# A change to a kernel

A Trainium2 kernel in Tile. Each change is traced through the code before it is run; then its result is given, and at the end why.

## The inputs

From the reference program:

~~~python
kernel_name = 'mk_perceiver_d2_seqx_r8_276f8c'
~~~

The reference program's inputs, by name, type and shape:

~~~text
x: float32 [8, 64, 512]
ctx_4096: float32 [8, 1601, 512]
L0_xattn_Wq: float32 [512, 4096]
L0_xattn_bq: float32 [4096]
L0_xattn_Wkv: float32 [512, 2048]
L0_xattn_bkv: float32 [2048]
L0_xattn_Wo: float32 [4096, 512]
L0_xattn_bo: float32 [512]
L0_attn_W_in: float32 [2048, 512]
L0_attn_conv_w: float32 [1024, 4]
L0_attn_conv_b: float32 [1024]
L0_attn_W_x: float32 [64, 1024]
L0_attn_W_dt: float32 [1024, 32]
L0_attn_b_dt: float32 [1024]
L0_attn_A_log: float32 [1024, 16]
L0_attn_D: float32 [1024]
L0_attn_W_out: float32 [512, 1024]
L0_ffn_weight: float32 [512, 512]
L0_ffn_bias: float32 [512]
L1_attn_wq: float32 [512, 512]
L1_attn_wk: float32 [512, 512]
L1_attn_wv: float32 [512, 512]
L1_attn_wo: float32 [512, 512]
L1_ffn_w_gate: float32 [8, 170, 64]
L1_ffn_w_up: float32 [8, 170, 64]
L1_ffn_w_down: float32 [8, 64, 170]
~~~

## The kernel

This version passes the check below. Parts that the changes do not touch are left out, as marked.

~~~python
from contextlib import ExitStack
import concourse.bass as bass
import concourse.tile as tile
from concourse import bass_isa, mybir
from concourse.masks import make_identity
from concourse._compat import with_exitstack
FP = mybir.dt.float32
FR = mybir.dt.float32r
AF = mybir.ActivationFunctionType
ALU = mybir.AluOpType
AX = mybir.AxisListType
PSUM = bass.MemoryType.PSUM
DRAM = bass.MemoryType.DRAM
P = 128
D = 512
NC = 4
T = 64
LK = 1601
LP = 1602
NKV = 8
G = 4
NT = 13
TAIL = LK - 12 * P
BLK = [(0, 256), (256, 256), (512, 256), (768, 256), (1024, 256), (1280, 322)]
SPLITS = [[0, 1, 2], [3, 4, 5]]
DIN = 1024
NCH = 8
NST = 16
HO = 1360
H8 = 170
NDN = 11
ISC = 128.0 ** -0.5
LAST_STAGE = 6
WOB = 4
KVB, OB = 4, 1
BUFS = {"a2": 4, "lv": 3, "bc": 1, "xpad": 1, "b2": 6, "b4": 3, "w2": 4, "xr": 3}
BUFS_TAIL = {"a2": 6, "lv": 3, "du": 2, "bc": 2, "xpad": 4, "s4": 5, "da": 2, "kb": 2, "b2": 8, "b4": 3, "w2": 12, "xr": 3}
def tiles_of(split):
    out = []
    for k in SPLITS[split]:
        out += [2 * k, 2 * k + 1]
        if k == 5:
            out.append(12)
    return out
def rows_of(t):
    return TAIL if t == 12 else P
class Kernel:
    def __init__(self, ctx, tc, ins, out):
        self.ctx, self.tc, self.nc = ctx, tc, tc.nc
        self.i = ins
        self.out = out
        self.B = ins["x"].shape[0] // T
        self.n = 0
    def nm(self, s):
        self.n += 1
        return f"{s}_{self.n}"
    def sb(self, tag, shape, dt=FP, bufs=None, pool=None):
        if pool is None:
            pool, bufs = self.cp, bufs or self.bufs.get(tag)
        return pool.tile(shape, dt, name=self.nm(tag), tag=tag, bufs=bufs)
    def split(self, hi, lo, src, bias=None, eng=None):
        nc = self.nc
        eng = eng or nc.vector
        if bias is None:
            nc.scalar.copy(hi, src)
            eng.tensor_tensor(lo, src, hi.bitcast(FP), ALU.subtract)
        else:
            nc.scalar.activation(hi, src, AF.Identity, bias=bias)
            eng.scalar_tensor_tensor(lo, src, bias, hi.bitcast(FP), ALU.add, ALU.subtract)
    def rsqrt(self, out, v, eps, scale, pool, shape):
        nc = self.nc
        big = shape[1] > 1
        w = self.sb("a2" if big else "rsq_w", shape, pool=None if big else pool)
        t = self.sb("a2" if big else "rsq_t", shape, pool=None if big else pool)
        eps = eps[: shape[0]]
        nc.scalar.activation(w, v, AF.Ln, bias=eps, scale=scale)
        nc.scalar.activation(w, w, AF.Exp, scale=-0.5)
        if big:
            nc.vector.tensor_scalar(t, v, scale, eps, ALU.mult, ALU.add)
            nc.vector.tensor_tensor(t, t, w, ALU.mult)
        else:
            nc.vector.scalar_tensor_tensor(t, v, eps, w, ALU.add, ALU.mult)
        nc.vector.scalar_tensor_tensor(t, t, -0.5, w, ALU.mult, ALU.mult)
        nc.vector.scalar_tensor_tensor(out, t, 1.5, w, ALU.add, ALU.mult)
    def recip(self, out, w):
        nc = self.nc
        nc.scalar.activation(out, w, AF.Ln)
        nc.scalar.activation(out, out, AF.Exp, scale=-1.0)
        nc.vector.tensor_tensor(w, w, out, ALU.mult)
        nc.vector.scalar_tensor_tensor(out, w, 2.0, out, ALU.subtract, ALU.mult, reverse0=True)
    def layernorm(self, out, x, n, pool):
        nc = self.nc
        st = self.sb("ln_st", [P, 6], pool=pool)
        mv = self.sb("ln_mv", [P, 2], pool=pool)
        rs = self.sb("ln_rs", [P, 1], pool=pool)
        nc.vector.bn_stats(st[:n], x)
        nc.vector.bn_aggr(mv[:n], st[:n])
        self.rsqrt(rs[:n], mv[:n, 1:2], self.eps5, 1.0, pool, [n, 1])
        nc.vector.tensor_scalar(out, x, mv[:n, 0:1], rs[:n], ALU.subtract, ALU.mult)
    def consts(self):
        nc, i = self.nc, self.i
        c = self.ctx.enter_context(self.tc.tile_pool(name="const", bufs=1))
        self.c = c
        self.ident = c.tile([P, P], FP, name="ident")
        make_identity(nc, self.ident)
        self.eps5 = c.tile([P, 1], FP, name="eps5")
        nc.gpsimd.memset(self.eps5, 1e-5)
        self.eps6 = c.tile([P, 1], FP, name="eps6")
        nc.gpsimd.memset(self.eps6, 1e-6)
        def ld(name, shape):
            t = c.tile(shape, FP, name="c_" + name)
            nc.sync.dma_start(out=t, in_=i[name])
            return t
        self.bq = ld("bq", [P, 32])
        self.bk = ld("bk", [P, NKV])
        self.bv = ld("bv", [P, NKV])
    def consts2(self):
        nc, i = self.nc, self.i
        c = self.c
        def ld(name, shape):
            t = c.tile(shape, FP, name="c_" + name)
            nc.sync.dma_start(out=t, in_=i[name])
            return t
        self.cw = ld("conv_w", [P, NCH, 4])
        self.cb = ld("conv_b", [P, NCH])
        self.bdt = ld("b_dt", [P, NCH])
        alog = ld("A_log", [P, NCH, NST])
        self.Dp = ld("Dp", [P, NCH])
        self.sgn_in = ld("sgn_in", [P, NC, 8])
        self.sgn_dn = ld("sgn_dn", [P, NDN, 8])
        self.rot = ld("rot", [P, 3])
        self.causal = ld("causal", [P, T])
        self.hmask = ld("hmask", [P, 8])
        self.rblk = ld("rblk", [64, 64])
        self.rmean = ld("rmean", [64, 1])
        self.A = c.tile([P, NCH, NST], FP, name="c_A")
        nc.scalar.activation(self.A, alog, AF.Exp)
        nc.vector.tensor_scalar(self.A, self.A, -1.0, None, ALU.mult)
    def scratch(self):
        d = self.ctx.enter_context(self.tc.tile_pool(name="scr", bufs=1, space=DRAM))
        self.d = d
        def t(name, shape):
            return d.tile(shape, FP, name="d_" + name)
        B = self.B
        self.wk_s = [t(f"wk{k}", [P, 2, NC, P]) for k in range(NKV)]
        self.wv_s = [t(f"wv{k}", [P, 2, NC, 256]) for k in range(NKV // 2)]
        self.q_s = [t(f"q{k}", [B, P, 2, G, T]) for k in range(NKV)]
        self.wout_s = [t(f"wout{h}", [P, 2, D]) for h in range(NCH)]
        self.wat_s = [[t(f"wat{m}_{c}", [P, 2, D]) for c in range(NC)] for m in range(4)]
        self.ffn_s = [t(f"ffn{c}", [P, D]) for c in range(NC)]
        self.gu_s = [[t(f"gu{m}_{c}", [P, HO]) for c in range(NC)] for m in range(2)]
        self.dn_s = [t(f"dn{c}", [P, D]) for c in range(NDN)]
        self.bc_s = [t(f"bc{g}", [32, P]) for g in range(B // 2)]
    def q_ln(self, p):
        nc, i = self.nc, self.i
        self.qp = p
        NQ = self.B * T
        self.qT = p.tile([P, 2, NC, NQ], FR, name="q_lnT", bufs=1)
        for g in range((NQ + P - 1) // P):
# ... lines 160 to 163 left out
            self.layernorm(ln[:n], xt[:n], n, p)
            tp = self.acc()
            for c in range(NC):
                nc.tensor.transpose(tp[:, c * P : c * P + n], ln[:n, c * P : (c + 1) * P], self.ident[:n, :n])
            tpv = tp.rearrange("p (c t) -> p c t", t=P)[:, :, :n]
            self.split(self.qT[:, 0, :, g * P : g * P + n], self.qT[:, 1, :, g * P : g * P + n], tpv)
    def q_split(self, src, w):
        nc, p = self.nc, self.qp
        t = self.sb("q_w", [P, NC, w], pool=p, bufs=2)
        nc.sync.dma_start(out=t, in_=src)
        h = self.sb("q_wh", [P, 2, NC, w], FR, pool=p, bufs=2)
        self.split(h[:, 0], h[:, 1], t)
        return h
    def q_head(self, kv):
        nc, i, p = self.nc, self.i, self.qp
        NQ = self.B * T
        nc.sync.dma_start(out=self.wk_s[kv], in_=self.q_split(i["Wk"][kv], P).bitcast(FP))
        for gh in range(2):
            wh = self.q_split(i["Wq"][kv, :, :, gh * 256 : (gh + 1) * 256], 256)
            qt = [self.sb("q_t", [P, self.B, 2, T], FR, pool=p, bufs=3) for _ in range(2)]
            for g in range(2):
                ps = self.acc()
                k = 0
                for c in range(NC):
                    for a, b in ((0, 0), (0, 1), (1, 0)):
                        nc.tensor.matmul(
                            ps[:, :NQ], lhsT=wh[:, a, c, g * P : (g + 1) * P], rhs=self.qT[:, b, c, :], start=k == 0, stop=k == 11
                        )
                        k += 1
                psv = ps[:, :NQ].rearrange("p (b t) -> p b t", t=T)
                h = kv * G + gh * 2 + g
                self.split(qt[0][:, :, g, :], qt[1][:, :, g, :], psv, bias=self.bq[:, h : h + 1])
                yield 2.6
            for hl in range(2):
                nc.sync.dma_start(
                    out=self.q_s[kv][:, :, hl, 2 * gh : 2 * gh + 2].rearrange("b p g t -> p b (g t)"),
                    in_=qt[hl].rearrange("p b g t -> p b (g t)").bitcast(FP),
                )
        if kv % 2 == 0:
            nc.sync.dma_start(out=self.wv_s[kv // 2], in_=self.q_split(i["Wv"][kv // 2], 256).bitcast(FP))
    def x_ctx(self, b, k):
        nc = self.nc
        o, w = BLK[k]
        if k == 5:
            t = self.sb("cxt", [P, 2, NC, 322], FR, pool=self.xp, bufs=1)
        else:
            t = self.sb("cxb", [P, 2, NC, 256], FR, pool=self.xp, bufs=5)
            if k == 0:
                nc.gpsimd.memset(t.bitcast(FP), 0.0)
        for c in range(NC):
            st = self.sb("cst", [P, 322], pool=self.xp, bufs=2)
            nc.sync.dma_start(out=st[:, :w], in_=self.i["ctxT"][b, c, :, o : o + w])
            self.split(t[:, 0, c, :], t[:, 1, c, :], st[:, :w], eng=nc.gpsimd)
        self.ctxb[(b, k)] = t
    def x_v(self, b, j, ts):
        nc = self.nc
        if j not in self.wv_t:
            w = self.sb("wv", [P, 2, NC, 256], FR, pool=self.xp, bufs=1)
            nc.sync.dma_start(out=w.bitcast(FP), in_=self.wv_s[j])
            self.wv_t = {j: w}
        w = self.wv_t[j]
        for tp in ts:
            ps = self.px.tile([P, 2, 256], FP, name=self.nm("v_ps"), tag="kv", bufs=KVB)
            vt = self.sb("v", [P, 2, 256], pool=self.xp, bufs=7)
            for u, t in enumerate(tp):
                blk, o = (5, 256) if t == 12 else (t // 2, (t % 2) * P)
                r = rows_of(t)
                cx = self.ctxb[(b, blk)]
                k = 0
                for c in range(NC):
                    for a, m in ((0, 0), (0, 1), (1, 0)):
                        nc.tensor.matmul(ps[:r, u], lhsT=cx[:, a, c, o : o + r], rhs=w[:, m, c, :], start=k == 0, stop=k == 11)
                        k += 1
                self.v[(b, j, t)] = vt[:, u]
                if u < len(tp) - 1:
                    yield 1.28
            nc.scalar.copy(vt[:r, : len(tp)], ps[:r, : len(tp)])
            yield 1.28
    def x_ks(self, b, i, s):
        nc = self.nc
        if s == 0:
            w = self.sb("wk", [P, 2, NC, P], FR, pool=self.xp, bufs=2)
            nc.sync.dma_start(out=w.bitcast(FP), in_=self.wk_s[i])
            q = self.sb("q", [P, 2, 256], FR, pool=self.xp, bufs=2)
            nc.sync.dma_start(out=q.bitcast(FP), in_=self.q_s[i][b].rearrange("p l g t -> p l (g t)"))
            self.wq[(b, i)] = (w, q)
        w, q = self.wq[(b, i)]
        ts = tiles_of(s)
        S = self.sb("S", [P, 7, 256], pool=self.xp, bufs=2)
        def kblock(blk):
            wd = BLK[blk][1]
            cx = self.ctxb[(b, blk)]
            ps = self.px.tile([P, D], FP, name=self.nm("k_ps"), tag="kv", bufs=KVB)
            k = 0
            for c in range(NC):
                for a, m in ((0, 0), (0, 1), (1, 0)):
                    nc.tensor.matmul(ps[:, :wd], lhsT=w[:, a, c, :], rhs=cx[:, m, c, :], start=k == 0, stop=k == 11)
                    k += 1
            kt = self.sb("kt", [P, 2, 322], FR, pool=self.xp, bufs=3)
            self.split(kt[:, 0, :wd], kt[:, 1, :wd], ps[:, :wd], bias=self.bk[:, i : i + 1])
            return kt
        def sblock(blk, kt, n):
            for g in [(0, 1)] + ([(2,)] if blk == 5 else []):
                sp = self.px.tile([P, 2, 256], FP, name=self.nm("s_ps"), tag="kv", bufs=KVB)
                r = P
                for gi, u in enumerate(g):
                    r = rows_of(2 * blk + u)
                    for k, (a, m) in enumerate(((0, 0), (0, 1), (1, 0))):
                        nc.tensor.matmul(sp[:r, gi, :], lhsT=kt[:, a, u * P : u * P + r], rhs=q[:, m, :], start=k == 0, stop=k == 2)
                nc.scalar.copy(S[:r, n : n + len(g), :], sp[:r, : len(g), :])
                n += len(g)
        blks = SPLITS[s]
        kt = kblock(blks[0])
        for n, blk in enumerate(blks):
            yield 1.3
            kn = kblock(blks[n + 1]) if n + 1 < len(blks) else None
            sblock(blk, kt, 2 * n)
            kt = kn
            yield 0.65
        nf = len([t for t in ts if t != 12])
        mx = self.sb("mx", [P, 256], pool=self.xp, bufs=1)
        nc.vector.tensor_reduce(mx, S[:, :nf, :].rearrange("p n q -> p q n"), AX.X, ALU.max)
        if nf < len(ts):
            nc.vector.tensor_tensor(mx[:TAIL], mx[:TAIL], S[:TAIL, nf, :], ALU.max)
        if s > 0:
            nc.vector.tensor_tensor(mx, mx, self.M[(b, i, s - 1)], ALU.max)
        M = self.sb("M", [P, 256], pool=self.xp, bufs=4)
        nc.gpsimd.partition_all_reduce(M, mx, P, bass_isa.ReduceOp.max)
        self.M[(b, i, s)] = M
        if s > 0:
            e = self.M[(b, i, s - 1)]
            nc.vector.tensor_tensor(e, e, M, ALU.subtract)
            nc.scalar.activation(e, e, AF.Exp, scale=ISC)
            self.e[(b, i, s)] = e
        for n0 in range(0, len(ts), 2):
            n1 = min(n0 + 2, len(ts))
            r = rows_of(ts[n1 - 1])
            m = n1 - n0
            sv = S[:r, n0:n1, :]
            nc.vector.tensor_tensor(sv, sv, M[:r, None, :].to_broadcast([r, m, 256]), ALU.subtract)
            nc.scalar.activation(sv, sv, AF.Exp, scale=ISC)
        self.pt[(b, i, s)] = S
        ss = self.sb("ss", [P, 256], pool=self.xp, bufs=3)
        nc.vector.tensor_reduce(ss, S[:, :nf, :].rearrange("p n q -> p q n"), AX.X, ALU.add)
        if nf < len(ts):
            nc.vector.tensor_tensor(ss[:TAIL], ss[:TAIL], S[:TAIL, nf, :], ALU.add)
        if s > 0:
            t = self.ss[(b, i, s - 1)]
            nc.gpsimd.tensor_tensor(t, t, self.e[(b, i, s)], ALU.mult)
            nc.gpsimd.tensor_tensor(ss, ss, t, ALU.add)
        self.ss[(b, i, s)] = ss
        yield 0.01
    def x_av(self, b, i, s):
        nc = self.nc
        ts = tiles_of(s)
        po = self.px.tile([P, 256], FP, name=self.nm("o_ps"), tag="o", bufs=OB)
        j, hc = i // 2, (i % 2) * P
        S = self.pt[(b, i, s)]
        for n, t in enumerate(ts):
            r = rows_of(t)
            nc.tensor.matmul(po, lhsT=self.v[(b, j, t)][:r, hc : hc + P], rhs=S[:r, n], start=n == 0, stop=n == len(ts) - 1)
        yield 0.43 * len(ts)
        if s == 0:
            oa = self.sb("oA", [P, 256], pool=self.xp, bufs=2)
            nc.scalar.copy(oa, po)
            self.oa[(b, i)] = oa
        else:
            oa, e = self.oa[(b, i)], self.e[(b, i, s)]
            R, r = self.M[(b, i, s)], self.ss[(b, i, s)]
            nc.gpsimd.partition_all_reduce(R, self.ss[(b, i, s)], P, bass_isa.ReduceOp.add)
            nc.gpsimd.tensor_tensor(oa, oa, e, ALU.mult)
            nc.vector.tensor_tensor(oa, po, oa, ALU.add)
            self.recip(r, R)
            nc.vector.tensor_tensor(oa, oa, r, ALU.mult)
            ot = self.sb("ot", [P, 256], pool=self.xp, bufs=2)
            nc.scalar.activation(ot, oa, AF.Identity, bias=self.bv[:, i : i + 1])
            self.ot[(b, i)] = ot
            yield 0.01
    def x_wo(self, b, j):
        nc = self.nc
        q0, n = self.place[b]
        if j == 0 and q0 == 0:
            x = self.xw.tile([P, D], FP, name=self.nm("x1"), tag="x1")
            self.x1[b] = x
            nc.sync.dma_start(out=x[:n], in_=self.i["x"][b * T : b * T + n, :])
            bo = self.sb("wo", [P, D], pool=self.xp, bufs=WOB)
            nc.sync.dma_start(out=bo, in_=self.i["bo"])
            nc.gpsimd.tensor_tensor(x[:n], x[:n], bo[:n], ALU.add)
        x = self.x1[b - q0 // T][q0 : q0 + T]
        ps = self.acc()
        for h in range(2 * G):
            w = self.sb("wo", [P, D], pool=self.xp, bufs=WOB)
            nc.sync.dma_start(out=w, in_=self.i["Wo"][2 * j * G + h])
            ot = self.ot[(b, 2 * j + h // G)]
            r0 = (h % 2) * T
            nc.tensor.matmul(ps[r0 : r0 + T], lhsT=ot[:, (h % G) * T : (h % G + 1) * T], rhs=w, start=h < 2, stop=h >= 2 * G - 2)
            if h % 2:
                yield 0.85
        t = self.sb("wo", [P, D], pool=self.xp, bufs=WOB)[q0 : q0 + T]
        o0 = T - q0
        nc.scalar.copy(t, ps[o0 : o0 + T])
        nc.vector.tensor_tensor(x, ps[q0 : q0 + T], x, ALU.add)
        nc.vector.tensor_tensor(x, x, t, ALU.add)
        yield 0.01
    def x_all(self, batches):
        self.wv_t, self.v, self.wq, self.M, self.e, self.ss, self.pt, self.oa, self.ctxb, self.ot, self.x1 = {}, {}, {}, {}, {}, {}, {}, {}, {}, {}, {}
        units, vwork = [], []
        pairs = [(b, j) for b in batches for j in range(NKV // 2)]
        for n, (b, j) in enumerate(pairs):
            units += [(b, 2 * j + h, s) for s in range(2) for h in range(2)]
            nxt = pairs[n + 1] if n + 1 < len(pairs) else None
            vwork += [((b, j), [(6, 7), (8, 9)]), ((b, j), [(10, 11), (12,)]), (nxt, [(0, 1)]), (nxt, [(2, 3), (4, 5)])]
        def need(b, s):
            for k in SPLITS[s]:
                if (b, k) not in self.ctxb:
                    self.x_ctx(b, k)
        def ks(u):
            need(u[0], u[2])
            for c in self.x_ks(*u):
                yield c, None
        def v(pr, ts):
            need(pr[0], 1 if ts[0][0] >= 6 else 0)
            for c in self.x_v(pr[0], pr[1], ts):
                yield c, None
        def q(kv):
            if kv < NKV:
                for _ in self.q_head(kv):
                    yield 0, None
# ... lines 392 to 395 left out
        wo = None
        for n, u in enumerate(units):
            if n + 1 < len(units):
                yield from ks(units[n + 1])
            if wo:
# ... lines 401 to 405 left out
            for c in self.x_av(*u):
                yield c, None
            pr, ts = vwork[n]
            if pr is not None:
                yield from v(pr, ts)
            if n < 16 and n % 2 == 1:
                yield from q(n // 2 + 2)
# ... lines 413 to 417 left out
    def prep(self):
        nc, i = self.nc, self.i
        self.consts2()
        def hilo(src, dst):
            w = self.sb("b2", [P, D])
            nc.sync.dma_start(out=w, in_=src)
            t = self.sb("b4", [P, 2, D], FR)
            self.split(t[:, 0], t[:, 1], w, eng=nc.gpsimd)
            nc.sync.dma_start(out=dst, in_=t.bitcast(FP))
# ... lines 427 to 450 left out
        self.s_ffn = self.c.tile([P, 1], FP, name="s_ffn")
# ... lines 452 to 474 left out
        self.oct = self.c.tile([P, 3], FP, name="s_oct")
        self.othr = self.c.tile([P, 2, 3], FP, name="s_othr")
# ... lines 477 to 503 left out
        for c in range(NDN):
            tern(2, i["downM"][c], self.sgn_dn[:, c, :], self.dn_s[c], D, (8, 64))
            yield 2
    def lnT(self, x, n, hl=True, tg="b2"):
        ln = self.sb(tg, [P, D])
        self.layernorm(ln, x, P, self.cp)
        return self.trT(ln, n, hl, tg)
    def trT(self, ln, n, hl=True, tg="b2"):
        nc = self.nc
        tp = self.acc().rearrange("p (c t) -> p c t", t=P)
        for c in range(NC):
            nc.tensor.transpose(tp[:, c, :], ln[:, c * P : (c + 1) * P], self.ident)
        if hl:
            r = self.sb("b4", [P, 2, NC, P], FR)
            self.split(r[:, 0], r[:, 1], tp)
            return lambda c, a: r[:, a, c, :]
        r = self.sb(tg, [P, NC, P], FP)
        nc.scalar.copy(r, tp)
        return lambda c, a: r[:, c, :]
    def acc(self):
        return self.pc.tile([P, D], FP, name=self.nm("acc"), tag="acc", bufs=self.accb)
    def silu(self, x, e, r):
        nc = self.nc
        nc.scalar.activation(e, x, AF.Exp, scale=-1.0)
        nc.vector.tensor_scalar(e, e, 1.0, 1e38, ALU.add, ALU.min)
        self.recip(r, e)
        nc.vector.tensor_tensor(x, x, r, ALU.mult)
    def lin(self, lt, wts, N=D, exact=False, tg="w2"):
        ps = self.acc()[:, :N]
        for c, w in enumerate(wts):
            self.mm3(ps, lambda a: lt(c, a), w, N, c == 0, c == len(wts) - 1, exact, tg)
        return ps
    def mm3(self, ps, lhsT, wt, N, start, stop, exact=False, tg="w2"):
        nc = self.nc
        if exact:
# ... lines 539 to 548 left out
        nc.tensor.matmul(ps, lhsT=lhsT(0), rhs=wh, start=start, stop=False)
        if not exact:
            nc.tensor.matmul(ps, lhsT=lhsT(0), rhs=wl, start=False, stop=False)
        nc.tensor.matmul(ps, lhsT=lhsT(1), rhs=wh, start=False, stop=stop)
# ... lines 553 to 557 left out
        def ffn(x, xo):
            ps = self.lin(self.lnT(x, n), self.ffn_s, exact=True)
            yield 6
            fb = self.sb("b2", [P, D])
            nc.sync.dma_start(out=fb, in_=i["ffn_b"])
            nc.gpsimd.tensor_tensor(fb, fb, x, ALU.add)
            nc.vector.scalar_tensor_tensor(xo, ps, self.s_ffn, fb, ALU.mult, ALU.add)
            yield 3
# ... lines 566 to 577 left out
    def mamba(self, gi, x, xo):
        nc, i = self.nc, self.i
        tail = self.tail
        lt = self.lnT(x, P, hl=False, tg="a2")
        u = self.sb("lv", [P, NCH, 2, T])
        def proj(m):
            w = self.sb(self.tw, [P, NC, P])
            nc.sync.dma_start(out=w, in_=i["W_inT"][m])
            ps = self.acc()
            for k in range(NC):
                nc.tensor.matmul(ps[:, :P], lhsT=w[:, k, :], rhs=lt(k, 0), start=k == 0, stop=k == NC - 1)
            return ps[:, :P].rearrange("p (b t) -> p b t", t=T)
        def gate(c, z):
            nc.scalar.copy(z[:, c % 4], proj(NCH + c))
            if c % 4 == 3:
                self.silu(z, self.sb("a2", [P, 4, 2, T]), self.sb("a2", [P, 4, 2, T]))
        for c in range(NCH):
            psv = proj(c)
            xp = self.sb("xpad", [P, 2, T + 3])
            nc.gpsimd.memset(xp[:, :, 0:3], 0.0)
            nc.scalar.copy(xp[:, :, 3:], psv)
            uc = u[:, c]
            nc.scalar.activation(uc, xp[:, :, 0:T], AF.Identity, bias=self.cb[:, c : c + 1], scale=self.cw[:, c, 0:1])
            for t in range(1, 4):
                nc.vector.scalar_tensor_tensor(uc, xp[:, :, t : t + T], self.cw[:, c, t : t + 1], uc, ALU.mult, ALU.add)
            yield 2
            if c % 4 == 3:
# ... lines 605 to 608 left out
        ps = self.acc()
        for c in range(NCH):
            nc.tensor.matmul(ps[:64, :P], lhsT=wx[:, c, :], rhs=u[:, c].rearrange("p b t -> p (b t)"), start=c == 0, stop=c == NCH - 1)
        sm = self.sb("sm", [64, P], bufs=1)
        nc.scalar.copy(sm, ps[:64, :P])
        sq = self.sb("a2", [64, P])
        nc.vector.tensor_tensor(sq, sm, sm, ALU.mult)
        ps2 = self.acc()
        nc.tensor.matmul(ps2[:64, :P], lhsT=self.rblk, rhs=sq, start=True, stop=True)
        rs = self.sb("a2", [64, P])
        self.rsqrt(rs, ps2[:64, :P], self.eps6, self.rmean, self.cp, [64, P])
# ... lines 620 to 623 left out
        for h in range(2):
# ... lines 625 to 627 left out
            for c in range(4):
                cs = slice(c * P, (c + 1) * P)
                nc.tensor.matmul(ps[:, cs], lhsT=wdt[:, cs], rhs=sm[:32], start=True, stop=True)
            for c in range(4):
                nc.scalar.activation(
# ... lines 633 to 641 left out
        HS = self.hs
        nh = NST // HS
        dus = None if tail else self.sb("lv", [P, NCH, 2, T])
        def bcast(sh):
            bc = self.sb("bc", [P, 2, HS, 2, T])
            for a in range(2):
                r = a * NST + sh * HS
                nc.sync.dma_start(
                    out=bc[:, a].rearrange("p s b t -> p (s b t)"),
                    in_=self.bc_s[gi][r : r + HS].rearrange("r t -> (r t)")[None, :].to_broadcast([P, HS * P]),
                )
            return bc
        def scan(c, sh, bc):
            da = self.sb(self.td, [P, HS, 2, T])
            for s in range(HS):
                k = sh * HS + s
                nc.scalar.activation(da[:, s], dt[:, c], AF.Exp, scale=self.A[:, c, k : k + 1])
            nc.gpsimd.memset(da[:, :, :, 0:1], 0.0)
            du = self.sb("du", [P, 2, T]) if tail else dus[:, c]
            if tail or sh == 0:
                nc.gpsimd.tensor_tensor(du, dt[:, c], u[:, c], ALU.mult)
            h = self.sb(self.ts, [P, HS, 2, T])
            nc.gpsimd.tensor_tensor(h, bc[:, 0], du[:, None].to_broadcast([P, HS, 2, T]), ALU.mult)
            hf, df = h.rearrange("p s b t -> p (s b t)"), da.rearrange("p s b t -> p (s b t)")
            nc.vector.tensor_tensor_scan(hf, df, hf, 0.0, ALU.mult, ALU.add)
            (nc.gpsimd if c % 2 and not tail else nc.vector).tensor_tensor(h, h, bc[:, 1], ALU.mult)
            return h
        wps = None
        if tail:
            bcs = [bcast(sh) for sh in range(nh)]
            wps = self.acc()
            yps = {}
            def finish(c):
                uc = u[:, c]
                nc.vector.scalar_tensor_tensor(uc, uc, self.Dp[:, c : c + 1], yps[c][:, :P].rearrange("p (b t) -> p b t", t=T), ALU.mult, ALU.add)
                nc.vector.tensor_tensor(uc, uc, z[:, c], ALU.mult)
                self.mamba_out(c, uc, wps)
            for c in range(NCH):
                yps[c] = self.acc()
                for sh in range(nh):
                    h = scan(c, sh, bcs[sh])
                    for s in range(HS):
                        k = sh * HS + s
                        nc.tensor.matmul(yps[c][:, :P], lhsT=self.ident, rhs=h[:, s].rearrange("p b t -> p (b t)"), start=k == 0, stop=k == NST - 1)
                if c:
                    finish(c - 1)
                yield 15
            finish(NCH - 1)
        else:
            for sh in range(nh):
                bc = bcast(sh)
                for c in range(NCH):
                    h = scan(c, sh, bc)
                    y = self.sb("y", [P, 2, T], bufs=1)
                    nc.vector.tensor_reduce(y.rearrange("p b t -> p (b t)"), h.rearrange("p s b t -> p (b t) s"), AX.X, ALU.add)
                    nc.vector.scalar_tensor_tensor(u[:, c], u[:, c], self.Dp[:, c : c + 1] if sh == 0 else 1.0, y, ALU.mult, ALU.add)
                    yield 16.0 / nh
            wps = self.acc()
            for c in range(NCH):
                if c % 4 == 0:
                    z = self.sb("a2", [P, 4, 2, T])
                gate(c, z)
                yield 0.8
                if c % 4 == 3:
                    uc = u[:, c - 3 : c + 1]
                    nc.vector.tensor_tensor(uc, uc, z, ALU.mult)
                    for k in range(c - 3, c + 1):
                        self.mamba_out(k, u[:, k], wps)
                        yield 1
        nc.vector.tensor_tensor(xo, wps, x, ALU.add)
    def mamba_out(self, c, uc, ps):
        yt = self.sb("a2", [P, 2, P], FR)
        self.split(yt[:, 0, :], yt[:, 1, :], uc.rearrange("p b t -> p (b t)"))
        self.mm3(ps, lambda a: yt[:, a, :], self.wout_s[c], D, c == 0, c == NCH - 1, tg=self.t4)
    def softplus(self, x, shape):
        nc = self.nc
        z = self.sb("a2", shape)
        w = self.sb("a2", shape)
        l = self.sb("a2", shape)
        q = self.sb("a2", shape) if self.tail else w
        nc.scalar.activation(z, x, AF.Abs)
        nc.scalar.activation(z, z, AF.Exp, scale=-1.0)
        nc.vector.tensor_scalar(w, z, 1.0, None, ALU.add)
        nc.scalar.activation(l, w, AF.Ln)
        nc.vector.scalar_tensor_tensor(w, w, -1.0, z, ALU.add, ALU.subtract)
        nc.vector.tensor_tensor(l, l, w, ALU.subtract)
        nc.gpsimd.tensor_scalar(q, z, 1.0 / 3.0, -0.5, ALU.mult, ALU.add)
        nc.gpsimd.tensor_tensor(q, q, z, ALU.mult)
        nc.gpsimd.tensor_scalar(q, q, 1.0, None, ALU.add)
        nc.gpsimd.tensor_tensor(q, q, z, ALU.mult)
        nc.vector.tensor_tensor(q, q, l, ALU.subtract)
        nc.vector.scalar_tensor_tensor(q, z, 2e-3, q, ALU.is_lt, ALU.mult)
        nc.vector.tensor_tensor(l, l, q, ALU.add)
        nc.vector.scalar_tensor_tensor(x, x, 0.0, l, ALU.max, ALU.add)
    def xattn1(self, bs, x, xo):
        nc, i = self.nc, self.i
        lt = self.lnT(x, P, hl=False)
        GW = [(0, 256), (0, 256), (1, 256), (1, 256), (2, 192), (2, 192), (2, 194)]
        SW = [512, 512, 577]
        TS = ((0, 4), (4, 8), (8, NT))
        def scores(k, b):
            q0 = k * T
            if self.tail:
                s = self.sb("bc", [T, LP])
                S = [s[:, :512], s[:, 512:1024], s[:, 1024:]]
            else:
                S = [self.sb("b2", [T, 512]), self.sb("b2", [T, 512]), self.sb("b2", [T, 578])]
            o = 0
            for m, w in GW:
# ... lines 751 to 753 left out
                for c in range(2):
                    for half in range(2):
                        nc.tensor.matmul(
                            ps[half * T : half * T + T, :w], lhsT=lt(2 * half + c, 0)[:, q0 : q0 + T], rhs=cx[:, 2 * half + c, :w], start=c == 0, stop=c == 1
                        )
                lo = self.sb("b2", [T, 256])
                nc.scalar.copy(lo[:, :w], ps[T:, :w])
                so = o - 512 * m
                nc.vector.tensor_tensor(S[m][:, so : so + w], ps[:T, :w], lo[:, :w], ALU.add)
                o += w
                yield 2
            nm = self.sb("s1m", [T, 4])
            for m in range(3):
                nc.vector.tensor_reduce(nm[:, m : m + 1], S[m][:, : SW[m]], AX.X, ALU.max)
            nc.vector.tensor_reduce(nm[:, 3:4], nm[:, 0:3], AX.X, ALU.max, negate=True)
            sm2 = self.sb("s1s", [T, 4])
            for m in range(3):
                nc.scalar.activation(S[m][:, : SW[m]], S[m][:, : SW[m]], AF.Exp, bias=nm[:, 3:4], accum_out=sm2[:, m : m + 1])
            sm = sm2[:, 3:4]
            nc.vector.tensor_reduce(sm, sm2[:, 0:3], AX.X, ALU.add)
            nc.vector.reciprocal(sm, sm)
            yield 3
            return S, sm
        def values(k, b, S, sm):
            q0 = k * T
            pts = []
            for m, (t0, t1) in enumerate(TS):
                pt = self.sb("b2", [P, 5, T])
                tp = self.acc().rearrange("p (t q) -> p t q", q=T)
                for t in range(t0, t1):
                    r = rows_of(t)
                    nc.tensor.transpose(tp[:r, t - t0, :], S[m][:, (t - t0) * P : (t - t0) * P + r], self.ident[:T, :T])
                e = min(t1, 12) - t0
                nc.scalar.copy(pt[:, :e, :], tp[:, :e, :])
# ... lines 788 to 842 left out
        ps = self.lin(lt, self.wat_s[2], tg=self.t4)
# ... lines 844 to 890 left out
        ss = []
# ... lines 892 to 899 left out
        ps = self.lin(ot, self.wat_s[3], tg=self.t4)
        nc.vector.tensor_tensor(xo, ps, x, ALU.add)
        yield 4
    def ffn1(self, x, xo):
# ... lines 904 to 907 left out
        def lins(o, w):
            gu = []
            for m in range(2):
                ps = self.lin(lt, [g[:, o : o + w] for g in self.gu_s[m]], N=w, exact=True)
                t = self.sb("b2", [P, D])
                nc.scalar.activation(t[:, :w], ps, AF.Copy, scale=self.oct[:, m : m + 1])
                gu.append(t)
                yield 2
            gus[o] = gu
# ... lines 917 to 920 left out
        for o, w in cols:
# ... lines 922 to 930 left out
            if w % P:
                nc.gpsimd.memset(h[:, w : nk * P], 0.0)
            tp = self.acc().rearrange("p (c t) -> p c t", t=P)
            for c in range(nk):
                nc.tensor.transpose(tp[:, c, :], h[:, c * P : (c + 1) * P], self.ident)
            ht = self.sb("b4", [P, 2, NC, P], FR)
            self.split(ht[:, 0, :nk], ht[:, 1, :nk], tp[:, :nk])
            for c in range(nk):
                cc = o // P + c
                self.mm3(dn, lambda a: ht[:, a, c, :], self.dn_s[cc], D, cc == 0, cc == NDN - 1, True, self.tn)
            yield 4
        nc.vector.scalar_tensor_tensor(xo, dn, self.oct[:, 2:3], x, ALU.mult, ALU.add)
    def setup(self, **env):
        self.__dict__.update(env)
    def run(self):
        nc, tc, ctx = self.nc, self.tc, self.ctx
        nc.scalar.preload_act_table_set("natural_log_exp_and_others")
        self.setup(bufs=BUFS, accb=3, hs=4, tail=False, ahead=1, **TAGS)
        self.pc = ctx.enter_context(tc.tile_pool(name="pc", bufs=2, space=PSUM))
        xctx = ctx.enter_context(ExitStack())
        self.px = xctx.enter_context(tc.tile_pool(name="px", bufs=2, space=PSUM))
        self.consts()
        self.scratch()
        self.xw = ctx.enter_context(tc.tile_pool(name="xw", bufs=2))
        self.xp = xctx.enter_context(tc.tile_pool(name="xp", bufs=2))
        qctx = ctx.enter_context(ExitStack())
        self.q_ln(qctx.enter_context(tc.tile_pool(name="qp", bufs=2, side="right")))
        B = self.B
        sizes = GROUPS.get(B) or [1] * B
        groups, k = [], 0
        for m in sizes:
            groups.append(list(range(k, k + m)))
            k += m
        self.place = {b: (k * T, len(g) * T) for g in groups for k, b in enumerate(g)}
        side = []
        def start(gen, now, cost, end):
            env = {k: getattr(self, k) for k in ENV}
            side.append({"gen": gen, "cost": cost, "got": 0.0, "t0": now, "end": end, "env": env})
        def advance(now):
            base = {k: getattr(self, k, None) for k in ENV}
            for c in list(side):
# ... lines 972 to 975 left out
                while c["got"] < goal:
                    try:
                        c["got"] += next(c["gen"])
                    except StopIteration:
                        if PRINT_COST:
                            print("side", c["got"])
                        side.remove(c)
# ... lines 983 to 985 left out
        for cost, fin in self.x_all(list(range(B))):
            xdone += cost
            advance(xdone / X_COST)
            if fin == 0:
                qctx.close()
                self.cp = ctx.enter_context(tc.tile_pool(name="cp", bufs=2, side="right"))
                start(self.prep(), xdone / X_COST, PREP_COST, PREP_END)
            if fin is not None and gi < len(groups) and groups[gi][-1] == fin:
                g = groups[gi]
                now = xdone / X_COST
                last = gi == len(groups) - 1
                if last:
                    xctx.close()
                    self.pc = ctx.enter_context(tc.tile_pool(name="pt", bufs=3, space=PSUM))
                    self.cp = ctx.enter_context(tc.tile_pool(name="tp", bufs=2))
                    self.setup(bufs=BUFS_TAIL, accb=5, hs=8, tail=True, ahead=2, **TAGS_TAIL)
                start(self.chain(gi, g), now, CHAIN_COST, now + SPAN[gi])
                if last:
                    side.insert(0, side.pop())
                gi += 1
        while side:
            now += 0.01
            advance(now)
TAGS = {"tw": "a2", "ts": "a2", "td": "a2", "tc4": "b4", "tk": "b2", "t4": "w2", "tl": "b2", "tn": "w2"}
TAGS_TAIL = {"tw": "w2", "ts": "s4", "td": "da", "tc4": "s4", "tk": "kb", "t4": "s4", "tl": "lv", "tn": "a2"}
ENV = ("cp", "pc", "bufs", "accb", "hs", "tail", "ahead", *TAGS)
GROUPS = {8: [2, 2, 2, 2], 2: [2]}
SPAN = [3.0, 3.0, 3.0, 0.2]
PREP_END = 2.2
X_COST = 236.0
PREP_COST = 120.0
PRINT_COST = False
CHAIN_COST = 377.0
@with_exitstack
def perceiver_kernel(ctx: ExitStack, tc: tile.TileContext, ins, out: bass.AP):
    Kernel(ctx, tc, ins, out).run()
def _oct():
    import numpy as np
    triples = [(1, 2, 3), (1, 4, 5), (1, 7, 6), (2, 4, 6), (2, 5, 7), (3, 4, 7), (3, 6, 5)]
    J = np.zeros((8, 8), np.int64)
    S = np.zeros((8, 8), np.float32)
    def put(j, i, k, s):
        J[i, k], S[i, k] = j, s
    put(0, 0, 0, 1.0)
    for i in range(1, 8):
        put(0, i, i, 1.0)
        put(i, 0, i, 1.0)
        put(i, i, 0, -1.0)
    for a, b, c in triples:
        for x, y, z in ((a, b, c), (b, c, a), (c, a, b)):
            put(x, y, z, 1.0)
            put(y, x, z, -1.0)
    return J, S
def _layout(inp):
    import numpy as np
    f = np.float32
    B = inp["x"].shape[0]
# ... lines 1043 to 1064 left out
    r["b_dt"] = inp["L0_attn_b_dt"].reshape(NCH, P).T
    r["A_log"] = inp["L0_attn_A_log"].reshape(NCH, P, NST).transpose(1, 0, 2)
    r["Dp"] = inp["L0_attn_D"].reshape(NCH, P).T
    r["W_outT"] = inp["L0_attn_W_out"].T.reshape(NCH, P, D)
# ... lines 1069 to 1071 left out
    J, S = _oct()
    for name, key in (("gateM", "w_gate"), ("upM", "w_up")):
        w = inp["L1_ffn_" + key][J]
        r[name] = w.transpose(0, 3, 1, 2).reshape(NC, P, HO)
        r[key] = inp["L1_ffn_" + key].reshape(P, 680)
    w = inp["L1_ffn_w_down"][J].transpose(0, 3, 1, 2).reshape(HO, D)
    dn = np.zeros((NDN * P, D), f)
# ... lines 1079 to 1086 left out
    t = np.tile(np.arange(T, dtype=f), 2)
    r["rot"] = np.stack([np.cos(t), -np.sin(t), np.sin(t)], axis=1).astype(f)
    q = np.tile(np.arange(T), 2)[:, None]
# ... lines 1090 to 1093 left out
    r["rmean"] = (1.0 / np.array([32.0] * 32 + [16.0] * 32))[:, None].astype(f)
    return {k: np.ascontiguousarray(v) for k, v in r.items()}
def kernel(**inputs):
    import numpy as _np
    import concourse.bacc as _bacc
    import concourse.tile as _tile
    from concourse import mybir as _mybir
    from concourse.bass_utils import run_bass_kernel_spmd as _run
    nc = _bacc.Bacc("TRN2", target_bir_lowering=False, num_devices=1)
    arrays, ins = {}, {}
    for name, a in _layout({k: _np.asarray(v) for k, v in inputs.items()}).items():
        arrays[f"in_{name}_dram"] = a
        ins[name] = nc.dram_tensor(f"in_{name}_dram", a.shape, _mybir.dt.from_np(a.dtype), kind="ExternalInput").ap()
    B = inputs["x"].shape[0]
    out = nc.dram_tensor("out_0_dram", (B * T, D), _mybir.dt.from_np(_np.dtype("float32")), kind="ExternalOutput").ap()
# ... lines 1109 to 1113 left out
~~~

## The check

Each version is built for the chip and then run in the instruction-level simulator with its race detector on. The run must end, and the outputs must be finite and agree with the reference within bounds. A version can fail by a data race, a semaphore race, a deadlock, NaN or inf, wrong values, a read of memory that it has not written, or a refusal by the build. The simulator fills memory that was never written with NaN and refuses most reads of bytes that still belong to an earlier tile. Tile gives a tile its slot at its first write; tiles of one tag take their slots in the order in which the code first writes them, while other ready work may be reordered; a deadlock over slots is found when the kernel is built.

## Change 1, to the kernel above

~~~diff
--- before.py
+++ after.py
@@ -33,6 +33,8 @@
 LAST_STAGE = 6
 WOB = 4
 KVB, OB = 4, 1
+HILO = (0, 3)
+VB, VRB, PHB = 5, 2, 1
 BUFS = {"a2": 4, "lv": 3, "bc": 1, "xpad": 1, "b2": 6, "b4": 3, "w2": 4, "xr": 3}
 BUFS_TAIL = {"a2": 6, "lv": 3, "du": 2, "bc": 2, "xpad": 4, "s4": 5, "da": 2, "kb": 2, "b2": 8, "b4": 3, "w2": 12, "xr": 3}
 def tiles_of(split):
@@ -208,8 +210,6 @@
             t = self.sb("cxt", [P, 2, NC, 322], FR, pool=self.xp, bufs=1)
         else:
             t = self.sb("cxb", [P, 2, NC, 256], FR, pool=self.xp, bufs=5)
-            if k == 0:
-                nc.gpsimd.memset(t.bitcast(FP), 0.0)
         for c in range(NC):
             st = self.sb("cst", [P, 322], pool=self.xp, bufs=2)
             nc.sync.dma_start(out=st[:, :w], in_=self.i["ctxT"][b, c, :, o : o + w])
@@ -224,7 +224,11 @@
         w = self.wv_t[j]
         for tp in ts:
             ps = self.px.tile([P, 2, 256], FP, name=self.nm("v_ps"), tag="kv", bufs=KVB)
-            vt = self.sb("v", [P, 2, 256], pool=self.xp, bufs=7)
+            exact = tp[0] // 2 in HILO
+            if exact:
+                vt = self.sb("vr", [P, 2, 2, 256], FR, pool=self.xp, bufs=VRB)
+            else:
+                vt = self.sb("v", [P, 2, 256], pool=self.xp, bufs=VB)
             for u, t in enumerate(tp):
                 blk, o = (5, 256) if t == 12 else (t // 2, (t % 2) * P)
                 r = rows_of(t)
@@ -234,10 +238,13 @@
                     for a, m in ((0, 0), (0, 1), (1, 0)):
                         nc.tensor.matmul(ps[:r, u], lhsT=cx[:, a, c, o : o + r], rhs=w[:, m, c, :], start=k == 0, stop=k == 11)
                         k += 1
-                self.v[(b, j, t)] = vt[:, u]
+                self.v[(b, j, t)] = vt[:, :, u] if exact else vt[:, u]
                 if u < len(tp) - 1:
                     yield 1.28
-            nc.scalar.copy(vt[:r, : len(tp)], ps[:r, : len(tp)])
+            if exact:
+                self.split(vt[:, 0], vt[:, 1], ps)
+            else:
+                nc.scalar.copy(vt[:r, : len(tp)], ps[:r, : len(tp)])
             yield 1.28
     def x_ks(self, b, i, s):
         nc = self.nc
@@ -249,7 +256,8 @@
             self.wq[(b, i)] = (w, q)
         w, q = self.wq[(b, i)]
         ts = tiles_of(s)
-        S = self.sb("S", [P, 7, 256], pool=self.xp, bufs=2)
+        Sr = self.sb("S", [P, 7, 256], FR, pool=self.xp, bufs=2)
+        S = Sr.bitcast(FP)
         def kblock(blk):
             wd = BLK[blk][1]
             cx = self.ctxb[(b, blk)]
@@ -295,6 +303,7 @@
             nc.vector.tensor_tensor(e, e, M, ALU.subtract)
             nc.scalar.activation(e, e, AF.Exp, scale=ISC)
             self.e[(b, i, s)] = e
+        hi = {}
         for n0 in range(0, len(ts), 2):
             n1 = min(n0 + 2, len(ts))
             r = rows_of(ts[n1 - 1])
@@ -302,8 +311,10 @@
             sv = S[:r, n0:n1, :]
             nc.vector.tensor_tensor(sv, sv, M[:r, None, :].to_broadcast([r, m, 256]), ALU.subtract)
             nc.scalar.activation(sv, sv, AF.Exp, scale=ISC)
-        self.pt[(b, i, s)] = S
-        ss = self.sb("ss", [P, 256], pool=self.xp, bufs=3)
+            if ts[n0] // 2 in HILO:
+                hi[n0] = self.sb("ph", [P, 2, 256], FR, pool=self.xp, bufs=PHB)
+                nc.scalar.copy(hi[n0], sv)
+        ss = self.sb("ss", [P, 256], pool=self.xp, bufs=2)
         nc.vector.tensor_reduce(ss, S[:, :nf, :].rearrange("p n q -> p q n"), AX.X, ALU.add)
         if nf < len(ts):
             nc.vector.tensor_tensor(ss[:TAIL], ss[:TAIL], S[:TAIL, nf, :], ALU.add)
@@ -312,16 +323,29 @@
             nc.gpsimd.tensor_tensor(t, t, self.e[(b, i, s)], ALU.mult)
             nc.gpsimd.tensor_tensor(ss, ss, t, ALU.add)
         self.ss[(b, i, s)] = ss
+        for n0, h in hi.items():
+            nc.gpsimd.tensor_tensor(Sr[:, n0 : n0 + 2], S[:, n0 : n0 + 2], h.bitcast(FP), ALU.subtract)
+        self.pt[(b, i, s)] = (S, Sr, hi)
         yield 0.01
     def x_av(self, b, i, s):
         nc = self.nc
         ts = tiles_of(s)
         po = self.px.tile([P, 256], FP, name=self.nm("o_ps"), tag="o", bufs=OB)
         j, hc = i // 2, (i % 2) * P
-        S = self.pt[(b, i, s)]
+        S, Sr, hi = self.pt[(b, i, s)]
+        mm = []
         for n, t in enumerate(ts):
             r = rows_of(t)
-            nc.tensor.matmul(po, lhsT=self.v[(b, j, t)][:r, hc : hc + P], rhs=S[:r, n], start=n == 0, stop=n == len(ts) - 1)
+            v = self.v[(b, j, t)]
+            if n // 2 * 2 in hi:
+                h = hi[n // 2 * 2][:, n % 2]
+                lo = Sr[:, n]
+                mm += [(1, v[:, a, hc : hc + P], x) for a, x in ((0, h), (1, h), (0, lo))]
+            else:
+                mm.append((0, v[:r, hc : hc + P], S[:r, n]))
+        mm.sort(key=lambda m: m[0])
+        for k, (_, v, x) in enumerate(mm):
+            nc.tensor.matmul(po, lhsT=v, rhs=x, start=k == 0, stop=k == len(mm) - 1)
         yield 0.43 * len(ts)
         if s == 0:
             oa = self.sb("oA", [P, 256], pool=self.xp, bufs=2)
@@ -1014,7 +1038,7 @@
 PREP_END = 2.2
 X_COST = 236.0
 PREP_COST = 120.0
-PRINT_COST = False
+PRINT_COST = True
 CHAIN_COST = 377.0
 @with_exitstack
 def perceiver_kernel(ctx: ExitStack, tc: tile.TileContext, ins, out: bass.AP):
~~~

### Trace

1. The diff, in order.
- New constants: `HILO = (0, 3)`, `VB, VRB, PHB = 5, 2, 1`.
- `x_ctx`: the gpsimd memset of the `cxb` tile for `k == 0` goes.
- `x_v`: tag `v` goes from 7 slots to 5. A new tag `vr`, [P, 2, 2, 256] FR with 2 slots, serves tile pairs 0 and 3. The evacuation of those pairs becomes `self.split(vt[:, 0], vt[:, 1], ps)`.
- `x_ks`: the `S` tile is declared FR as `Sr`, with `S` an FP bitcast. A new tag `ph`, [P, 2, 256] FR with 1 slot, is written by `nc.scalar.copy(hi[n0], sv)`. Tag `ss` goes from 3 slots to 2. A gpsimd subtract writes the low part into `Sr`. `self.pt` now holds a triple.
- `x_av`: the matmul list is built, sorted and issued in one group into `po`.
- `PRINT_COST = True`.

2. Removed memset. Does any `cxb` byte then go unwritten? For `k == 0` the width is 256, and the loop over `c` in 0..3 writes `t[:, 0, c, :]` through `nc.scalar.copy` and `t[:, 1, c, :]` through the gpsimd subtract. That covers all 2 x 4 x 256 elements before any matmul reads them. The memset carried no data that survived. Closed by the split line.

3. `v` and `vr` slots. Per (b, j) the pairs are (0,1), (2,3), (4,5), (6,7), (8,9), (10,11), (12,). `tp[0] // 2` gives 0, 1, 2, 3, 4, 5, 6. Pairs 0 and 3 go to `vr` (2 tiles); pairs 1, 2, 4, 5, 6 go to `v` (5 tiles). One full set of seven is held, as it was in seven slots. The next set's (0,1) is requested in `vwork` after the third unit of the pair, so it takes the `vr` slot of the old (0,1), whose readers are the two s = 0 units, already coded before it. The next (6,7) then takes the old (6,7), read last by the fourth unit; its `x_v` call comes after that unit's `x_av` in code. No cycle there.

4. The exact split in `x_v`. `ps` is [P, 2, 256] and both halves are written for pairs 0 and 3, each with 128 rows. ACT copies PSUM to `hi`, and VectorE subtracts with one PSUM input (`src`) and one SBUF input. One PSUM tensor input is allowed. Legal.

5. `ph` with one slot. For s = 0, `ts` is 0..5 and `ts[0] // 2 = 0` hits HILO; for s = 1, `ts` is 6..12 and `ts[0] // 2 = 3` hits it. That is one `ph` per `x_ks` call, read last by `x_av` of the same unit. In `x_all`, `yield from ks(units[n + 1])` precedes `x_av(*u)`, so the next `ph` is coded before the last read of the present one. Is that a cycle? The matmuls of `x_av(n)` need `po`, the `v` tiles, `S(n)` and `ph(n)`, none of which depends on `ph(n+1)`. They can be scheduled while the copy to `ph(n+1)` waits. It costs overlap but closes no loop by itself.

6. `ss` with two slots. The unit order for one (b, j) is (2j, s0), (2j+1, s0), (2j, s1), (2j+1, s1). Name their `ss` tiles A, B, C, D. The call passes `pool=self.xp, bufs=2`, so `sb` keeps 2 as the slot count.
- Unit 0: `tensor_reduce(ss, ...)` first-writes A; it takes slot 0. `s > 0` is false, so A is only stored in `self.ss[(b, i, 0)]`.
- Unit 1: B takes slot 1 in the same way.
- Unit 2 (i = 2j, s = 1): `ss = self.sb("ss", ...)`, then `nc.vector.tensor_reduce(ss, S[:, :nf, :]...)` is the first write of C. It needs a free slot.

7. Can A be free by then? A's remaining accessors are `nc.gpsimd.tensor_tensor(t, t, self.e[(b, i, s)], ALU.mult)` and `nc.gpsimd.tensor_tensor(ss, ss, t, ALU.add)`, where `t` is A and `ss` is C. The add reads and writes C, so it comes after C's first write. A is released only after that add. C's first write therefore waits on A's release, and A's release waits on C's first write.

8. Can B be free instead? B's last accessor is the same add in unit 3, into D. D is first written after C, since tiles of one tag get their first writes in code order. So B's release waits on D, D waits on C, and C waits on a slot. Neither slot can ever free. Reordering other ready work does not help, because every path to a release passes through C's first write.

9. Why did three slots work? With three, C takes slot 2, the add runs, A is released, and D takes slot 0. In the next pair the first tile needs B's or C's slot: B goes after unit 3's add, and C after unit 2's `x_av`, neither of which needs the new tile. Three is exactly the minimum, so the reduction crosses it on the first pair, for any batch.

10. Remaining places. Reading `S` for the `ss` sum precedes the gpsimd subtract in code, so the sum uses the full exponentials; the write-after-read is tracked on the same tile. The subtract's GpSimd operands are all SBUF. `x_av` uses h·v_hi + h·v_lo + lo·v_hi, with FR against FR and FP against FP; the pairing indices `n // 2 * 2` and `n % 2` match for n = 0, 1. `sv` has 128 rows for the `ph` pair, so `ph` is fully written. Slot growth per partition is +4096 (`v` and `vr`), +2048 (`ph`), -1024 (`ss`), a net 5120 bytes; the total cannot be formed because lines of other pools are left out. `PRINT_COST` only prints at build.

11. Weighing. The `ss` cycle is certain on every schedule and is met in the third `x_ks` call of the first pair. A space refusal is possible from 5 KiB of growth but not shown. The forecast is a slot deadlock, found while the kernel is built.

Verdict before the run: it deadlocks (chance of passing: 3 in 100).

### Result

The version deadlocked.

~~~text
DeadlockException: Deadlock detected!
Tile wo_254_1630 (needed by I-1631, InstDMACopy from kernel.py::380) is waiting for a slot of tag 'wo' of pool 'xp' (bufs=4); all of that tag's slots are held by wo_250_1618, wo_251_1621, wo_252_1624, wo_253_1627.
Tile x1_2531_15079 (needed by I-15080, InstDMACopy from kernel.py::372) is waiting for a slot of tag 'x1' of pool 'xw' (bufs=2); all of that tag's slots are held by x1_1389_8327, x1_247_1612.
Tile cst_556_3688 (needed by I-3689, InstDMACopy from kernel.py::215) is waiting for a slot of tag 'cst' of pool 'xp' (bufs=2); all of that tag's slots are held by cst_554_3680, cst_555_3684.
Tile cxb_553_3679 (needed by I-3682, InstTensorCopy from kernel.py::67) is waiting for a slot of tag 'cxb' of pool 'xp' (bufs=5); all of that tag's slots are held by cxb_119_761, cxb_124_778, cxb_49_345, cxb_54_362, cxb_59_379.
Tile ss_152_963 (needed by I-964, InstTensorReduce from kernel.py::318) is waiting for a slot of tag 'ss' of pool 'xp' (bufs=2); all of that tag's slots are held by ss_116_745, ss_79_485.
Tile ph_188_1202 (needed by I-1203, InstTensorCopy from kernel.py::316) is waiting for a slot of tag 'ph' of pool 'xp' (bufs=1); all of that tag's slots are held by ph_151_955.
Tile S_197_1272 (needed by I-1312, InstTensorCopy from kernel.py::281) is waiting for a slot of tag 'S' of pool 'xp' (bufs=2); all of that tag's slots are held by S_138_867, S_175_1114.
Tile o_ps_211_1360 (needed by I-1361, InstMatmult from kernel.py::348) is waiting for a slot of tag 'o' of pool 'px' (bufs=1); all of that tag's slots are held by o_ps_190_1216.
Tile wk_322_2115 (needed by I-2116, InstDMACopy from kernel.py::253) is waiting for a slot of tag 'wk' of pool 'xp' (bufs=2); all of that tag's slots are held by wk_195_1268, wk_231_1520.
Tile q_wh_301_1957 (needed by I-1958, InstTensorCopy from kernel.py::67) is waiting for a slot of tag 'q_wh' of pool 'qp' (bufs=2); all of that tag's slots are held by q_wh_289_1879, q_wh_295_1918.
[cut]
~~~

## Trying a fix

Steps 6 to 8 hold: ss_152 is C, refused by I-964 at line 318, while ss_79 and ss_116 are A and B. Summing the s = 1 terms into the spent mx tile and accumulating into A or B removes C and D, keeping two slots.

~~~diff
--- before.py
+++ after.py
@@ -315,5 +315,5 @@
                 hi[n0] = self.sb("ph", [P, 2, 256], FR, pool=self.xp, bufs=PHB)
                 nc.scalar.copy(hi[n0], sv)
-        ss = self.sb("ss", [P, 256], pool=self.xp, bufs=2)
+        ss = mx if s > 0 else self.sb("ss", [P, 256], pool=self.xp, bufs=2)
         nc.vector.tensor_reduce(ss, S[:, :nf, :].rearrange("p n q -> p q n"), AX.X, ALU.add)
         if nf < len(ts):
@@ -322,5 +322,6 @@
             t = self.ss[(b, i, s - 1)]
             nc.gpsimd.tensor_tensor(t, t, self.e[(b, i, s)], ALU.mult)
-            nc.gpsimd.tensor_tensor(ss, ss, t, ALU.add)
+            nc.gpsimd.tensor_tensor(t, t, ss, ALU.add)
+            ss = t
         self.ss[(b, i, s)] = ss
         for n0, h in hi.items():
~~~

Only s = 0 units now claim ss. The next pair's first claim waits on x_av of unit 2, coded earlier; its second waits on unit 3's. The next mx waits on the add, which needs nothing later. The reduce overwrites all of mx after partition_all_reduce read it, and the sum is unchanged. Space stays 5120 bytes above the passing version, as in change 1, and wrong values remain the main risk. Chance of passing: 80 in 100.

The patched version was refused by the build.

~~~text
DOES NOT COMPILE: [INTERNAL_ERROR] [NCC_INLA001] Unhandled exception with message: === BIR verification failed ===
Reason: Instruction output is consumed by FP32r matmult I-755 but is not rounded to FP32r
Instruction: I-440
Opcode: TensorCopy
Instruction Source: (TensorCopy: I-440)Source Kernel "kernel:"File "kernel.py",line 281
Output index: 0
Argument AP:
Access Pattern: [[1792,128],[1,512]]
Offset: 0
Memory Location: {S_66_400}@SB<0,79680>(128x7168)#Internal DebugInfo: <S_66_400||[128, 7, 256]>
[cut]
~~~

### A second try, on top of the first

The first fault is gone: no deadlock is reported, and the build now refuses a second fault that it hid. Matmult I-755 reads S_66 as FP32r, but TensorCopy I-440, line 281 in `sblock`, writes that tile through `S = Sr.bitcast(FP)` without rounding. The subtract and `Exp` also write it as FP; only the late low part goes through `Sr`. The change set this off by declaring `S` FR and feeding `lo = Sr[:, n]` to matmuls. Rounding the scores would spoil them, so the low part needs a location written only as FR: a second half of `ph`, with `S` plain FP again. That adds 2048 bytes per partition; `kt` at two slots returns 2592. The printed `vr` tiles are written only as FR by `split`. The message is cut after its first instruction.

~~~diff
--- before.py
+++ after.py
@@ -257,6 +257,5 @@
         w, q = self.wq[(b, i)]
         ts = tiles_of(s)
-        Sr = self.sb("S", [P, 7, 256], FR, pool=self.xp, bufs=2)
-        S = Sr.bitcast(FP)
+        S = self.sb("S", [P, 7, 256], pool=self.xp, bufs=2)
         def kblock(blk):
             wd = BLK[blk][1]
@@ -268,5 +267,5 @@
                     nc.tensor.matmul(ps[:, :wd], lhsT=w[:, a, c, :], rhs=cx[:, m, c, :], start=k == 0, stop=k == 11)
                     k += 1
-            kt = self.sb("kt", [P, 2, 322], FR, pool=self.xp, bufs=3)
+            kt = self.sb("kt", [P, 2, 322], FR, pool=self.xp, bufs=2)
             self.split(kt[:, 0, :wd], kt[:, 1, :wd], ps[:, :wd], bias=self.bk[:, i : i + 1])
             return kt
@@ -313,6 +312,6 @@
             nc.scalar.activation(sv, sv, AF.Exp, scale=ISC)
             if ts[n0] // 2 in HILO:
-                hi[n0] = self.sb("ph", [P, 2, 256], FR, pool=self.xp, bufs=PHB)
-                nc.scalar.copy(hi[n0], sv)
+                hi[n0] = self.sb("ph", [P, 2, 2, 256], FR, pool=self.xp, bufs=PHB)
+                nc.scalar.copy(hi[n0][:, 0], sv)
         ss = mx if s > 0 else self.sb("ss", [P, 256], pool=self.xp, bufs=2)
         nc.vector.tensor_reduce(ss, S[:, :nf, :].rearrange("p n q -> p q n"), AX.X, ALU.add)
@@ -326,6 +325,6 @@
         self.ss[(b, i, s)] = ss
         for n0, h in hi.items():
-            nc.gpsimd.tensor_tensor(Sr[:, n0 : n0 + 2], S[:, n0 : n0 + 2], h.bitcast(FP), ALU.subtract)
-        self.pt[(b, i, s)] = (S, Sr, hi)
+            nc.gpsimd.tensor_tensor(h[:, 1], S[:, n0 : n0 + 2], h[:, 0].bitcast(FP), ALU.subtract)
+        self.pt[(b, i, s)] = (S, hi)
         yield 0.01
     def x_av(self, b, i, s):
@@ -334,5 +333,5 @@
         po = self.px.tile([P, 256], FP, name=self.nm("o_ps"), tag="o", bufs=OB)
         j, hc = i // 2, (i % 2) * P
-        S, Sr, hi = self.pt[(b, i, s)]
+        S, hi = self.pt[(b, i, s)]
         mm = []
         for n, t in enumerate(ts):
@@ -340,6 +339,6 @@
             v = self.v[(b, j, t)]
             if n // 2 * 2 in hi:
-                h = hi[n // 2 * 2][:, n % 2]
-                lo = Sr[:, n]
+                h = hi[n // 2 * 2][:, 0, n % 2]
+                lo = hi[n // 2 * 2][:, 1, n % 2]
                 mm += [(1, v[:, a, hc : hc + P], x) for a, x in ((0, h), (1, h), (0, lo))]
             else:
~~~

Both halves of ph get FR outputs, and S feeds only FP matmuls, so the rounding rule is met. ph still has one claim per unit, released by that unit's x_av. With two kt slots a third kblock waits only on an sblock coded earlier, so no cycle forms. Printed growth falls to 4576 bytes, below the previous 5120. Mixed FP and FR matmuls in one group, or another hidden fault, remain the risk. Chance of passing: 80 in 100.

The patched version passed the check.

The run confirms that two `ss` slots and one `ph` slot suffice and that the rounding refusal is gone; the patched version was not run on a chip. It cures both faults, giving up the third `kt` slot, which no run tested alone. "needs a location written only as FR" is too strong: `w.bitcast(FP)` DMAs write FR tiles that matmuls read. That rounding the scores would spoil them was not run.

## Why change 1 failed

Tile's rule decides the first fault: first writes within a tag follow code order, and a slot frees only after its tile's last access. The third slot protected these lines before the change, since the s = 1 sum could be written while both earlier sums were still live.

The second fault rests on a rule of the build: a compute instruction whose output an FP32r matmul takes must write it rounded to FP32r. The check was not satisfied here by a later FR write to part of the tile: a plain FP copy into `S` was named, though the subtract, the `Exp` and the low part's FR write follow it on the pair that the matmuls read as FR. Not every FP write is refused: the passing kernel's memset of zero into `t.bitcast(FP)` in `x_ctx` was accepted on a `cxb` tile that `split` then writes and the matmuls read as FR. Before the change `S` was plain FP and fed FP matmuls, so the rule did not touch it.

On a chip. The build stops while the instructions are being ordered, so no program exists and nothing reaches a chip.

The trace in hindsight. Steps 6 to 8 decided the deadlock, and they hold.

Step 3 is false in "One full set of seven is held, as it was in seven slots": on the printed order units 0 and 1 end the reads of pairs 0 to 2 before (10,11) and (12,) are written, so at most five pairs are live. Which pairs are first written before unit 0 rests on left-out lines.

Step 5's reading is borne out by the patched version, which passes with `PHB` at 1. Step 9's minimum of three holds for the sums as the change wrote them; with the s = 1 sum kept in `mx`, two are enough.

Step 10 matched the dtypes of the matmul operands but did not ask who else writes the FR tile `S`, and so missed the second fault. Its space doubt is settled for the patched version, which fits with a net growth of 4576 bytes.

To carry over. When a change lowers a tag's slot count, walk the tiles in first-write order and check whether an older tile's last access is an instruction that also needs the newer tile already written. If so, the count must cover every older tile that cannot be released before the new one is written, plus the new one. When a change lets FP32r matmuls read a tile, check every compute instruction that writes the tile, not just the last one.
